# A change to a kernel

A Trainium2 kernel in raw Bass. Each change is traced through the code before it is run; then its result is given, and at the end why.

## The inputs

From the reference program:

~~~python
kernel_name = 'mk_prb_d4_jaxref_r8_e63c30'
~~~

The reference program's inputs, by name, type and shape:

~~~text
L0_attn_x: float32 [4, 1024, 128]
L0_attn_W: float32 [128, 128]
L0_attn_bias: float32 [128]
L0_ffn_W_r: float32 [128, 128]
L0_ffn_W_k: float32 [128, 128]
L0_ffn_W_v: float32 [128, 128]
L0_ffn_mu_r: float32 [128]
L0_ffn_mu_k: float32 [128]
L1_attn_qkv: float32 [128, 3, 16, 64]
L1_attn_out_w: float32 [16, 64, 128]
L1_attn_rpe_bias: float32 [16, 256]
L1_ffn_gate_w: float32 [128, 8]
L1_ffn_gate_b: float32 [8]
L1_ffn_w1: float32 [8, 128, 512]
L1_ffn_b1: float32 [8, 512]
L1_ffn_w2: float32 [8, 512, 128]
L1_ffn_b2: float32 [8, 128]
L1_ffn_ln_g: float32 [128]
L1_ffn_ln_b: float32 [128]
L2_attn_Wq: float32 [128, 128]
L2_attn_Wk: float32 [128, 128]
L2_attn_Wv: float32 [128, 128]
L2_attn_Wo: float32 [128, 128]
L2_ffn_router_w: float32 [128, 8]
L2_ffn_router_b: float32 [8]
L2_ffn_w1: float32 [8, 128, 512]
L2_ffn_b1: float32 [8, 512]
L2_ffn_w2: float32 [8, 512, 128]
L2_ffn_b2: float32 [8, 128]
L2_ffn_ow1: float32 [128, 512]
L2_ffn_ob1: float32 [512]
L2_ffn_ow2: float32 [512, 128]
L2_ffn_ob2: float32 [128]
L3_attn_conv_w: float32 [128, 1, 3]
L3_attn_maa_x: float32 [128]
L3_attn_maa_w: float32 [128]
L3_attn_maa_k: float32 [128]
L3_attn_maa_v: float32 [128]
L3_attn_maa_r: float32 [128]
L3_attn_maa_g: float32 [128]
L3_attn_maa_w1: float32 [128, 160]
L3_attn_maa_w2: float32 [5, 32, 128]
L3_attn_time_decay: float32 [128]
L3_attn_decay_w1: float32 [128, 64]
L3_attn_decay_w2: float32 [64, 128]
L3_attn_Wr: float32 [128, 128]
L3_attn_Wk: float32 [128, 128]
L3_attn_Wv: float32 [128, 128]
L3_attn_Wg: float32 [128, 128]
L3_attn_Wo: float32 [128, 128]
L3_attn_ln_w: float32 [128]
L3_attn_ln_b: float32 [128]
L3_attn_gate_w: float32 [128, 128]
L3_attn_gate_b: float32 [128]
L3_ffn_W_r: float32 [128, 128]
L3_ffn_W_k: float32 [128, 128]
L3_ffn_W_v: float32 [128, 128]
L3_ffn_mu_r: float32 [128]
L3_ffn_mu_k: float32 [128]
~~~

## The kernel

This version passes the check below. Parts that the changes do not touch are left out, as marked.

~~~python
import concourse.bass as bass
from concourse import mybir
from contextlib import ExitStack
import numpy as np
F32 = mybir.dt.float32
BF16 = mybir.dt.bfloat16
U32 = mybir.dt.uint32
I32 = mybir.dt.int32
ALU = mybir.AluOpType
ACT = mybir.ActivationFunctionType
AX = mybir.AxisListType
P = 128
B, T = 4, 1024
N = B * T
NT = N // P
TT = T // P
CH = 512
CT = CH // P
TP = T + 2
LN_EPS = 1e-5
class Phase:
    def __init__(self, nc, tag):
        self.nc, self.tag, self.ctx, self.sems = nc, tag, ExitStack(), []
    def sb(self, name, shape, dt=F32):
        return self.ctx.enter_context(self.nc.sbuf_tensor(f"{self.tag}_{name}", shape, dt))
    def ps(self, name, shape=(P, CH), dt=F32):
        return self.ctx.enter_context(self.nc.psum_tensor(f"{self.tag}_{name}", list(shape), dt))
    def sem(self, name):
        s = self.nc.alloc_semaphore(f"{self.tag}_{name}")
        self.sems.append(s)
        return s
# ... lines 32 to 35 left out
def load_columns(sp, sem, dst, src, lo=0, hi=None):
    hi = hi or src.shape[1]
    cuts = list(range(lo, hi, 2048)) + [hi]
    for a, z in zip(cuts, cuts[1:]):
        sp.dma_start(dst[:, a:z], src[:, a:z]).then_inc(sem, 16)
    return 16 * (len(cuts) - 1)
def constants(nc, G, wts, first, small, tab, late):
    ph = Phase(nc, "init")
    loaded, made = ph.sem("loaded"), ph.sem("made")
    small_in, blank, scanned, filled, cut = (ph.sem(n) for n in ("smallin", "blank", "scanned", "filled", "cut"))
# ... lines 46 to 48 left out
    SR = qstack.shape[1]
# ... lines 50 to 53 left out
    with nc.Block() as block:
        @block.sync
        def _(sp):
            lo, n = rpe
            sp.dma_start(G["WA"][0:H, lo:lo + n + 1], wts[0][0:H, lo:lo + n + 1]).then_inc(small_in, 16)
# ... lines 59 to 62 left out
        def _(pool):
# ... lines 64 to 66 left out
            pool.memset(G["ident"][:, :], 0.0).then_inc(made, 1)
# ... lines 68 to 73 left out
            pool.affine_select(out=G["ident"][:, :], in_=G["ident"][:, :], compare_op=ALU.not_equal, fill=1.0,
                               base=0, pattern=[[-1, P]], channel_multiplier=1).then_inc(made, 1)
            pool.affine_select(out=G["tri"][:, :], in_=G["tri"][:, :], compare_op=ALU.is_ge, fill=0.0,
                               base=0, pattern=[[1, P]], channel_multiplier=-1).then_inc(made, 1)
# ... lines 78 to 106 left out
def layernorm(nc, G, tag, loads=None):
    ph = Phase(nc, tag)
    X, XNT = G["X"], G["XNT"]
    stats = ph.sb("stats", [P, NT, 6])
    mean, half, sq, m2, var, sd, rstd = (ph.sb(n, [P, NT]) for n in ("mean", "half", "sq", "m2", "var", "sd", "rstd"))
    XR = G["XR"]
# ... lines 113 to 115 left out
    stats_done, mv_done, sd_done, rstd_done = (ph.sem(n) for n in ("stats", "mv", "sd", "rstd"))
    xn_dve, tr_done, out_done = (ph.sem(n) for n in ("xndve", "tr", "out"))
    def scale(engine, n):
        return engine.tensor_scalar(XR[:, n, :], X[:, n, :], mean[:, n:n + 1], rstd[:, n:n + 1], ALU.subtract, ALU.mult)
    with nc.Block() as block:
# ... lines 121 to 163 left out
        def _(act):
            def deviation(h):
                cut = slice(h * H, (h + 1) * H)
                act.wait_ge(mv_done, h + 1)
                act.activation(sd[:, cut], var[:, cut], ACT.Sqrt, bias=G["eps"][:, 0:1], scale=0.25).then_inc(sd_done, 1)
# ... lines 169 to 176 left out
        def _(pe):
            for c in range(NT // CT):
# ... lines 179 to 181 left out
                for k in range(CT):
                    ins = pe.transpose(pst[c % NB][:, k * P:(k + 1) * P], XR[:, c * CT + k, :], G["ident"][:, :])
                ins.then_inc(tr_done, 1)
    ph.end()
def channel_mix(nc, G, tag, wr, wk, wv, mu_r, mu_k, attn=None):
    ph = Phase(nc, tag)
    X, XNT = G["X"], G["XNT"]
# ... lines 189 to 199 left out
    dx_done, mixed, rk_done, sig_done, relu_done, k2_done, v_done, prod_done, delta_done, tr_done, x_done, wc_psum, wc_done = (
        ph.sem(n) for n in names)
    def tokens(c, by):
        return XNT[:, c // 2, by + c % 2 * CH:by + (c % 2 + 1) * CH]
    with nc.Block() as block:
        @block.vector
        def _(dve):
# ... lines 207 to 227 left out
            def add(c):
                dve.wait_ge(tr_done, c + 1)
                rows = X[:, c * CT:(c + 1) * CT, :]
                dve.tensor_tensor(rows, rows, pst[c % NV][:, :].rearrange("p (k d) -> p k d", k=CT), ALU.add).then_inc(x_done, 1)
# ... lines 232 to 259 left out
        def _(pe):
# ... lines 261 to 278 left out
            def turn(c):
# ... lines 280 to 283 left out
                for k in range(CT):
                    ins = pe.transpose(pst[c % NV][:, k * P:(k + 1) * P], delta[:, s, k * P:(k + 1) * P], G["ident"][:, :])
# ... lines 286 to 300 left out
def attention(nc, G, tag, wq_all, wk_all, wv_all, wo_all, tab, scale, w1, w2, trips, sp_extra, pool_extra):
    ph = Phase(nc, tag)
    X, XNT, XR = G["X"], G["XNT"], G["XR"]
    HG = 2
    D = P // HG
    first_trip, end_trip = trips
    TRIPS = end_trip - first_trip
    NG = 2 * TRIPS
    IT = NG * B
# ... lines 310 to 314 left out
    chunk_at = {key: k for k, key in enumerate(chunks)}
    turn_at = {key: k for k, key in enumerate(turns)}
# ... lines 317 to 321 left out
    PT = ph.sb("PT", [P, 4, T])
    S_low = w1.rearrange("p (n t) -> p n t", n=4)
    S_high = XR[:, :, :].rearrange("p (n k) d -> p n (k d)", n=4)
    V = [w2[:, s * T:(s + 1) * T].rearrange("p (j d) -> p j d", j=TT) for s in range(2)]
    mU = [w2[:, (2 + s) * T:(3 + s) * T] for s in range(2)]
# ... lines 327 to 330 left out
    pO = ph.ps("O")
    pP = ph.ps("P")
    zeroed, w_ok, wv_ok, wo_ok = (ph.sem(n) for n in ("zeroed", "wok", "wvok", "wook"))
    tb_in = [ph.sem(f"tbin{s}") for s in range(2)]
    q_ps, k_ps, v_ps, q_sb, k_sb, v_sb = (ph.sem(n) for n in ("qps", "kps", "vps", "qsb", "ksb", "vsb"))
    s_ps, s_sb, p_sb, r_inv, n_sb = (ph.sem(n) for n in ("sps", "ssb", "psb", "rinvs", "nsb"))
    passed_dve, passed_pool = ph.sem("passeddve"), ph.sem("passedpool")
    t_ps, t_sb_a, t_sb_d, pv_ps, o_sb, y_ps, x_sb = (
        ph.sem(n) for n in ("tps", "tsba", "tsbd", "pvps", "osb", "yps", "xsb"))
    LEAD = 3
# ... lines 341 to 361 left out
    with nc.Block() as block:
# ... lines 363 to 380 left out
        def _(pool):
            def normalise(it, i):
                at, _, i0 = ahead(it, 0, i)
                pool.wait_ge(r_inv, at * TT + i0 + 1)
# ... lines 385 to 415 left out
        def _(pe):
# ... lines 417 to 427 left out
            def evacuated(it, job):
                if job == 0:
                    pe.wait_ge(v_sb, it * 2 + 2)
                elif job in (1, 2):
                    pe.wait_ge(q_sb, it * 2 + 2 + job)
                elif job == 3:
                    pe.wait_ge(k_sb, it * 2 + 3)
                elif job == 4:
# ... lines 436 to 438 left out
            def output(it, s, j):
                if j == 0:
                    pe.wait_ge(o_sb, it * 2 + 1)
# ... lines 442 to 447 left out
            def scores(it, b, i, c):
# ... lines 449 to 454 left out
                lo, hi = span(i0, c)
                for u in range(HG):
                    k = chunk_at[i0, c, u]
                    half = slice(u * D, (u + 1) * D)
                    pe.wait_ge(s_sb, at * R + k + 1)
                    pe.matmul(pS[k % NB][:, 0:hi - lo], Qf[half, b0 % 2, i0 * P:(i0 + 1) * P], Kf[half, b0 % 2, lo:hi],
                              start=True, stop=True).then_inc(s_ps, 1)
            def turn(it, i, u):
                pe.wait_ge(n_sb, it * U + i * HG + u + 1)
                for c in range(i // CT + 1):
                    k = turn_at[i, u, c]
                    pe.wait_ge((t_sb_a, t_sb_d)[k % 2], it * HALF + k // 2 + 1)
                    lo, hi = span(i, c)
                    for j in range(lo // P, hi // P):
                        ins = pe.transpose(pT[k % 2][:, j * P - lo:(j + 1) * P - lo], soft(i, u)[:, j * P:(j + 1) * P],
                                           G["ident"][:, :])
                    ins.then_inc(t_ps, 1)
            def values(it, s, i):
# ... lines 473 to 477 left out
                if i in (0, CT):
                    pe.wait_ge(o_sb, it * 2 + i // CT + 1)
                for j in range(i + 1):
                    for u in range(HG):
                        half = slice(u * D, (u + 1) * D)
                        ins = pe.matmul(pO[half, i % CT * P:(i % CT + 1) * P], V[s][:, j, half],
                                        PT[:, i % 2 * HG + u, j * P:(j + 1) * P], start=(j == 0), stop=(j == i))
                ins.then_inc(pv_ps, 1)
            def body(g2, gp, b):
# ... lines 487 to 490 left out
                for i in range(TT):
# ... lines 492 to 506 left out
                    for c in range(2):
                        scores(it, b, i + LEAD, c)
# ... lines 509 to 514 left out
            for job in range(6):
                if job in (1, 2):
                    pe.wait_ge(q_sb, job)
                elif job in (3, 4):
                    pe.wait_ge(k_sb, job - 2)
                elif job == 5:
                    pe.wait_ge(v_sb, 1)
                project(0, 0, job)
            for i in range(LEAD):
                scores(0, 0, i, 0)
            loops(pe, body)
            pe.wait_ge(v_sb, IT * 2 + 2)
            for j in range(2):
                output(IT, 0, j)
        @block.scalar
        def _(act):
# ... lines 531 to 537 left out
            def exponentials(it, i):
                at, _, i0 = ahead(it, 0, i)
                for u in range(HG):
                    n = i0 * HG + u
                    act.wait_ge(s_sb, NB + at * R + chunk_at[i0, i0 // CT, u] + 1)
                    act.activation(soft(i0, u), soft(i0, u), ACT.Exp, bias=nmax[:, n:n + 1], scale=-1.0,
                                   accum_out=rsum[:, n:n + 1]).then_inc(p_sb, 1)
            def copies(it, i, u):
                for c in range(i // CT + 1):
                    k = turn_at[i, u, c]
                    if k % 2 == 0:
                        lo, hi = span(i, c)
                        act.wait_ge(t_ps, it * R + k + 1)
                        act.copy(PT[:, i % 2 * HG + u, lo:hi], pT[0][:, 0:hi - lo]).then_inc(t_sb_a, 1)
            def empty(it, s, c):
                act.wait_ge(pv_ps, it * TT + CT * (c + 1))
                act.copy(mU[s][:, c * CH:(c + 1) * CH], pO[:, :]).then_inc(o_sb, 1)
# ... lines 555 to 569 left out
            act.sem_inc(o_sb, 1)
# ... lines 571 to 578 left out
        def _(dve):
# ... lines 580 to 582 left out
            def bias(g2, gp, b, i, c):
# ... lines 584 to 590 left out
                L = length(i0)
                lo, hi = span(i0, c)
                first, end = L - 1 - lo, L - hi - 1
                for u in range(HG):
# ... lines 595 to 598 left out
                    start = 3.0e38
# ... lines 600 to 603 left out
                    dve.tensor_tensor_reduce(out=soft(i0, u)[:, lo:hi], in0=pS[k % NB][:, 0:hi - lo],
                                             in1=tb[:, table, u, first:(end if end >= 0 else None):-1], scale=-1.0,
                                             scalar=start, op0=ALU.add, op1=ALU.min, accum_out=peak).then_inc(s_sb, 1)
            def copies(it, i, u):
                for c in range(i // CT + 1):
                    k = turn_at[i, u, c]
                    if k % 2:
                        lo, hi = span(i, c)
                        dve.wait_ge(t_ps, it * R + k + 1)
                        dve.tensor_copy(PT[:, i % 2 * HG + u, lo:hi], pT[1][:, 0:hi - lo]).then_inc(t_sb_d, 1)
            def inverse(it, i):
                at, _, i0 = ahead(it, 0, i)
                dve.wait_ge(p_sb, at * U + i0 * HG + HG)
                dve.reciprocal(rinv[:, i0 * HG:i0 * HG + HG], rsum[:, i0 * HG:i0 * HG + HG]).then_inc(r_inv, 1)
# ... lines 618 to 622 left out
            def body(g2, gp, b):
                it = number(g2, gp, b)
                s = b % 2
                for i in range(TT):
# ... lines 627 to 633 left out
                    for c in range(2):
                        bias(g2, gp, b, i + LEAD, c)
# ... lines 636 to 639 left out
            for i in range(LEAD):
                bias(0, 0, 0, i, 0)
            inverse(0, 0)
            loops(dve, body)
            for j in range(2):
                add(IT, B - 1, j)
    ph.end()
def alibi_attention(nc, G, V9, qstack, kstack, w1, w2, ybuf, R):
    ph = Phase(nc, "a2")
    HU = V9.shape[2]
    IT = V9.shape[1]
    HW = HU // 2
    SR = qstack.shape[1]
    MR = SR - 6
    ROW = (slice(0, SR), slice(64, 64 + SR))
    NS = 3
# ... lines 656 to 666 stand in the diff
    minus, res = w2[0:ROWS, 3 * CH:3 * CH + P], w2[0:ROWS, 3 * CH + P:3 * CH + 2 * P]
    mrow = ph.sb("mrow", [ROWS, 3, P], BF16)
    OT = w2[:, CH:3 * CH].rearrange("p (c t) -> p c t", c=2)
    rinv = ph.sb("rinv", [P, 2, CT, HU])
    SB = 3
    pS = [ph.ps(f"S{i}") for i in range(SB)]
    pE = [ph.ps(f"E{i}", (P, 2, CH)) for i in range(2)]
    pO = ph.ps("O")
# ... lines 675 to 681 stand in the diff
    zeroed, consts, cleared = ph.sem("zeroed"), ph.sem("consts"), ph.sem("cleared")
# ... lines 683 to 689 stand in the diff
    ring = {}
    def take(*use):
        ring[use] = len(ring)
    for k in range(STEPS):
        for u in range(HU):
            take("s", 0, k, u)
    for k in range(LEAD):
        for u in range(HU):
            take("s", 1, k, u)
        if k == 0:
            take("m", 0)
    for it in range(IT):
        for n in range(STEPS):
# ... lines 703 to 711 stand in the diff
    take("o", IT - 1, 1)
    with nc.Block() as block:
# ... lines 714 to 728 stand in the diff
                pool.tensor_tensor(res, minus, mrow[:, 0, :], ALU.subtract).then_inc(m_part, 1)
                pool.wait_ge(m_part, it * 3 + 2)
# ... lines 731 to 742 stand in the diff
                s, h = it % NS, it * HU
                for half in range(2):
                    for dst, src in ((QS, qstack), (KS, kstack)):
                        sp.dma_start(dst[s][ROW[half], :, :], bass.AP(src.tensor, (h + half) * SR * T,
                                                                      [[T, SR], [2 * SR * T, HW], [1, T]]))\
                          .then_inc(stack_in[s], 16)
            def maxima(it):
                s = it % NS
                for a in range(3):
                    if a < 2:
                        sp.wait_ge(m_part, it * 3 + (1, 3)[a])
                    else:
                        sp.wait_ge(m_row, it + 1)
                    for half in range(2):
                        r = 64 * half + MR + a
                        sp.dma_start(QS[s][r:r + 1, :, :].rearrange("o w (t q) -> o (w t) q", t=TT),
# ... lines 759 to 762 left out
            for it in range(IT - 1):
                maxima(it + 1)
                if it + NS < IT:
                    sp.wait_ge(e_ps, (it + 1) * EQ)
                    load(it + NS)
            for s in range(NS):
                uses = len(range(s, IT, NS))
# ... lines 770 to 772 left out
        def _(pe):
            def first(it, k, pair):
# ... lines 775 to 780 left out
                for half in range(2):
                    pe.wait_ge(ring_out, at + half + 1)
                    ins = pe.matmul(pS[(at + half) % SB][:, 0:n], QS[s][ROW[half], pair, i * P:(i + 1) * P],
                                    KS[s][ROW[half], pair, c * CH:c * CH + n], start=True, stop=True)
                    ins.then_inc(ring_in, 1)
            def turn_maxima(it):
                at = ring["m", it]
                pe.wait_ge(ring_out, max(at, SB + ring["s", it, STEPS - 1, HU - 1]) + 1)
                pe.transpose(pS[at % SB][0:ROWS, 0:P], mx[:, it % NS, :, :, :].rearrange("p h w t -> p (h w t)"),
                             G["ident"][:, :]).then_inc(ring_in, 1)
            def second(it, q):
                c, j = eunits[q // 2]
                s = it % NS
                if q == 0:
# ... lines 795 to 816 stand in the diff
                at = ring["o", it, c]
                pe.wait_ge(o_sb, 2 * it + c + 1)
                pe.wait_ge(ring_out, at + 1)
                for t in range(CT):
                    ins = pe.transpose(pS[at % SB][:, t * P:(t + 1) * P], OT[:, c, t * P:(t + 1) * P], G["ident"][:, :])
# ... lines 822 to 828 stand in the diff
            for k in range(LEAD):
                for pair in range(2):
                    first(1, k, pair)
                if k == 0:
# ... lines 833 to 855 stand in the diff
            def exponentials(it, q):
# ... lines 857 to 863 stand in the diff
                    act.wait_ge(ring_in, ring["o", it - 1, c] + 1)
                act.copy(OT[:, c, :], pO[:, :]).then_inc(o_sb, 1)
            act.sem_inc(e_sb, 2)
            act.wait_ge(cleared, 1)
# ... lines 868 to 876 stand in the diff
        @block.vector
        def _(dve):
            def maximum(it, k):
                i, c = sunits[k]
                s = it % NS
                n = min((c + 1) * CH, (i + 1) * P) - c * CH
                for u in range(HU):
                    at = ring["s", it, k, u]
                    peak = mx[:, s, u % 2, u // 2, i:i + 1]
                    before = mx2[:, s, u % 2, u // 2, i - CT:i - CT + 1]
                    dve.wait_ge(ring_in, at + 1)
                    if c < i // CT:
                        dve.tensor_reduce(before, pS[at % SB][:, 0:n], AX.X, ALU.max).then_inc(ring_out, 1)
                    else:
                        if at >= 2:
                            dve.wait_ge(ring_out, SB + at - 1)
                        dve.tensor_tensor_reduce(out=masked[:, at % 2, 0:n], in0=pS[at % SB][:, 0:n], in1=maskq[:, CH - n:CH], scale=1.0,
                                                 scalar=before if c else -3.0e38, op0=ALU.add, op1=ALU.max,
                                                 accum_out=peak).then_inc(ring_out, 1)
            def rows(it):
                at = ring["m", it]
                dve.wait_ge(ring_in, at + 1)
                if it:
                    dve.wait_ge(m_row, it)
                dve.tensor_scalar(minus, pS[at % SB][0:ROWS, 0:P], -1.0, None, ALU.mult).then_inc(ring_out, 1)
            def normalise(it, c):
                at = ring["o", it, c]
                v = pS[at % SB][:, :].rearrange("p (t u d) -> p t u d", t=CT, u=HU)
                dve.wait_ge(ring_in, at + 1)
                dve.reciprocal(rinv[:, c, :, :], v[:, :, :, 8]).then_inc(r_inv, 1)
                dve.wait_ge(r_inv, 2 * it + c + 1)
# ... lines 908 to 914 stand in the diff
                maximum(1, k)
                if k == 0:
                    rows(0)
            for it in range(IT):
# ... lines 919 to 927 stand in the diff
            normalise(IT - 1, 1)
    ph.end()
def alibi_out(nc, G, wo, R):
    ph = Phase(nc, "a2o")
    X = G["X"]
    mix = G["XR"][:, :, :].rearrange("p a b -> p (a b)").rearrange("p (i t c) -> p i t c", i=4 * B, t=TT)
    rows = ph.sb("rows", [P, 2, CT, 4, 32])
    mT = ph.sb("mT", [P, 2, CH])
    pT = [ph.ps(f"T{i}") for i in range(2)]
    pY = [ph.ps(f"Y{i}") for i in range(2)]
    r_sb, t_ps, t_sb, y_ps, y_sb = (ph.sem(n) for n in ("rsb", "tps", "tsb", "yps", "ysb"))
    chunks = NT // CT
    with nc.Block() as block:
        @block.tensor
        def _(pe):
            def turn(c):
# ... lines 944 to 946 left out
                for j in range(CT):
                    ins = pe.transpose(pT[c % 2][:, j * P:(j + 1) * P],
                                       rows[:, c % 2, j, :, :].rearrange("p g d -> p (g d)"), G["ident"][:, :])
# ... lines 950 to 969 left out
        def _(dve):
            def gather(c):
                b, h = divmod(c, TT // CT)
                if c >= 2:
                    dve.wait_ge(t_ps, c - 1)
                dve.tensor_copy(rows[:, c % 2, :, :, :].rearrange("p t g d -> p g t d"),
                                mix[:, 4 * b:4 * b + 4, h * CT:(h + 1) * CT, :]).then_inc(r_sb, 1)
            gather(0)
            dve.wait_ge(R["gathered"], 16 * NT)
            for c in range(chunks):
                if c + 1 < chunks:
                    gather(c + 1)
# ... lines 982 to 985 left out
def moe_route(nc, G, gw, gb, R):
    ph = Phase(nc, "f1r")
    XNT, XR = G["XNT"], G["XR"]
    E, W, TL = 8, R["width"], R["tiles"]
# ... lines 990 to 1005 left out
    pL, pC, pD, pE = (ph.ps(n) for n in ("L", "C", "D", "E"))
    const, own, bias_sb, bias_ps, lg_ps, both_sb, cnt_ps, dif_sb, ex_sb = (
        ph.sem(n) for n in ("const", "own", "biassb", "biasps", "lgps", "bothsb", "cntps", "difsb", "exsb"))
    ends_sb, ends_ps, past_sb, eid_ps, rows_out = (
        ph.sem(n) for n in ("endssb", "endsps", "pastsb", "eidps", "rowsout"))
    flat = "p n e -> p (n e)"
    with nc.Block() as block:
        @block.sync
        def _(sp):
            sp.dma_start(R["rows"].rearrange("(n p) d -> p n d", p=P), XR[:, :, :]).then_inc(rows_out, 16)
# ... lines 1016 to 1021 left out
        def _(pool):
            pool.memset(zrows[:, :], 0.0).then_inc(const, 1)
            pool.iota(io[:, :, :], [[0, NT], [1, E]], base=0, channel_multiplier=0,
                      allow_small_or_imprecise_dtypes=True).then_inc(const, 1)
            pool.iota(steps[:, :, :], [[0, E], [P, NT]], base=0, channel_multiplier=0,
                      allow_small_or_imprecise_dtypes=True).then_inc(const, 1)
            pool.iota(tile_io[:, :], [[1, TL]], base=0, channel_multiplier=0,
# ... lines 1029 to 1032 left out
        def _(pe):
            pe.wait_ge(bias_sb, 1)
            pe.matmul(pE[:, 0:E], G["ones"][0:E, :], dg[:, :], start=True, stop=True).then_inc(bias_ps, 1)
# ... lines 1036 to 1044 left out
            for k in range(2):
                ins = pe.matmul(pE[0:E, k:k + 1], ends[:, k, :], part[:, :], start=True, stop=True)
# ... lines 1047 to 1050 left out
        def _(act):
            act.wait_ge(dif_sb, 1)
            act.activation(ex[:, :], dif[:, :], ACT.Exp).then_inc(ex_sb, 1)
        @block.vector
        def _(dve):
# ... lines 1056 to 1060 left out
            dve.tensor_scalar(dg[:, :], G["ident"][0:E, 0:E], gb, None, ALU.mult).then_inc(bias_sb, 1)
            dve.wait_ge(bias_ps, 1)
            chain(dve.tensor_copy(gbr[:, :], pE[:, 0:E]))
# ... lines 1064 to 1106 left out
            chain(dve.tensor_copy(ends_e[:, :], pE[0:E, 0:2]))
            dve.tensor_scalar(from_end[:, :], tile_io[:, :], ends_e[:, 0:1], None, ALU.is_ge).then_inc(past_sb, 1)
            chain(dve.tensor_scalar(from_first[:, :], tile_io[:, :], ends_e[:, 1:2], None, ALU.is_ge))
# ... lines 1110 to 1114 left out
def moe_tiles(nc, G, w12, b2, R):
    ph = Phase(nc, "f1t")
# ... lines 1117 to 1130 left out
    rows_in = [ph.sem(f"rowsin{k}") for k in range(BL)]
    rows_out = [ph.sem(f"rowsout{k}") for k in range(2)]
    w_ok, b_ok, x_ps, x_sb, up, gelu, down, sum_sb, y_sb, spread_ps, spread_sb = (
        ph.sem(n) for n in ("wok", "bok", "xps", "xsb", "up", "gelu", "down", "sumsb", "ysb", "spreadps", "spreadsb"))
    with nc.Block() as block:
# ... lines 1136 to 1161 left out
        def _(pe):
            def turn(t):
# ... lines 1164 to 1167 left out
                pe.transpose(pX[t % 2][:, :], xs[:, t, 0:P], G["ident"][:, :]).then_inc(x_ps, 1)
# ... lines 1169 to 1185 left out
            for half in range(2):
                for e in range(4):
                    ins = pe.matmul(pU[half][:, e * P:(e + 1) * P], G["ident"][0:8, 4 * half + e:4 * half + e + 1].to_broadcast([8, P]),
# ... lines 1189 to 1236 left out
def routing(nc, G, layer):
    W, TL = P + 1, 2 * NT + 8
    def sb(name, shape, dt):
        return layer.enter_context(nc.sbuf_tensor("f1" + name, shape, dt))
# ... lines 1241 to 1243 left out
    R["rows"] = nc.dram_tensor("f1_rows", [N, P], F32).ap()
# ... lines 1245 to 1250 left out
def dispatch(R):
    ring, ring_in, sent = R["ring"], R["ring_in"], R["sent"]
    def fetch(sp):
        for k in range(2 * NT):
            if k >= 3:
                sp.wait_ge(sent[k % 3], 16 * (k // 3))
            sp.dma_start(ring[:, k % 3, 0:P], R["rows"][k % NT * P:(k % NT + 1) * P, :]).then_inc(ring_in[k % 3], 16)
# ... lines 1258 to 1265 left out
def collect(G, R, wts):
    def fetch(sp):
        G["in2_n"] = load_columns(sp, G["in2"], G["WB"], wts[1])
    def gather(pool, k):
        c, t = divmod(k, NT)
        place = bass.IndirectOffsetOnAxis(ap=R["slot"][:, c, t:t + 1], axis=0)
        if c == 0:
            pool.indirect_dma_start(out=R["acc"][:, t, :], out_offset=None, in_=R["outs"][:, :], in_offset=place)\
                .then_inc(R["gathered"], 16)
        else:
            if t == 0:
                pool.wait_ge(R["gathered"], 16 * NT)
            pool.indirect_dma_start(out=R["acc"][:, t, :], out_offset=None, in_=R["outs"][:, :], in_offset=place,
                                    compute_op=ALU.add).then_inc(R["joined"], 16)
    return fetch, gather
def moe_join(nc, G, rows, R):
    ph = Phase(nc, "f1j")
# ... lines 1283 to 1288 left out
    rows_in, st_done, mv_done, sd_done, rs_done, sh_done, on_done, g_done, x_done = (
        ph.sem(n) for n in ("rowsin", "st", "mv", "sd", "rs", "sh", "on", "g", "x"))
    wide = [P, CT, P]
    with nc.Block() as block:
        @block.sync
        def _(sp):
            sp.dma_start(lng[:, :], bass.AP(rows.tensor, 0, [[0, P], [1, P]])).then_inc(rows_in, 16)
            sp.dma_start(lnb[:, :], bass.AP(rows.tensor, P, [[0, P], [1, P]])).then_inc(rows_in, 16)
            sp.wait_ge(rows_in, 32)
        @block.scalar
        def _(act):
            for c in range(NT // CT):
                cols = slice(c * CT, (c + 1) * CT)
                act.wait_ge(mv_done, c + 1)
                act.activation(sd[:, cols], mv[:, cols, 1], ACT.Sqrt, bias=G["eps"][:, 0:1]).then_inc(sd_done, 1)
# ... lines 1304 to 1317 left out
        def _(dve):
# ... lines 1319 to 1327 left out
            for c in range(NT // CT):
                cols = slice(c * CT, (c + 1) * CT)
# ... lines 1330 to 1342 left out
def front(nc, G, rw, rb, w1, b1, w2, b2, ow1, ob1, ow2, rows, buf, ybuf, wq, wk, wv, V9, qstack, kstack, scale, R):
    ph = Phase(nc, "f2")
    X, XNT, XR = G["X"], G["XNT"], G["XR"]
    E, FC, CAP = 8, 4, 160
# ... lines 1347 to 1350 left out
    def carve(n):
        lo, used[0] = used[0], used[0] + n
        return G["WA"][:, lo:lo + n]
# ... lines 1354 to 1367 left out
        ph.sb(n, [P, NT]) for n in ("eid", "rank", "valid", "inval", "spare", "slot", "scf", "gaf", "tmp"))
    sc_i, ga_i = ph.sb("sci", [P, NT], U32), R["place"]
    NP = 4
    parts = ph.sb("parts", [P, NP, 3, T], BF16)
# ... lines 1372 to 1375 left out
    const, zeroed, scattered, loaded, ob_in = (ph.sem(n) for n in ("const", "zeroed", "scattered", "loaded", "obin"))
    bias_sb, bias_ps, lg_ps, own, one_hot, cnt_ps, slots_done = (
        ph.sem(n) for n in ("biassb", "biasps", "lgps", "own", "onehot", "cntps", "slots"))
    o_up, o_relu, o_down, o_sum, o_add = (ph.sem(n) for n in ("oup", "orelu", "odown", "osum", "oadd"))
    v_ps, v_sb, j_ps, j_high, j_rest, j_mid, j_low = (
        ph.sem(n) for n in ("vps", "vsb", "jps", "jhigh", "jrest", "jmid", "jlow"))
    parts_out = [ph.sem(f"partsout{n}") for n in range(NP)]
    bt_ps, bt_sb, up, act_up, dve_up, down, act_down, yt_ps, yt_sb = (
        ph.sem(n) for n in ("btps", "btsb", "up", "actup", "dveup", "down", "actdown", "ytps", "ytsb"))
    SR = qstack.shape[1]
# ... lines 1386 to 1389 left out
    def job(j):
        return j // 4, j // 2 % 2, j % 2, j // 2 % NP
    def ready(group):
        return ((group[-1] + 1) * P - 1) // CAP + 1
    with nc.Block() as block:
        @block.sync
        def _(sp):
            sp.dma_start(ob2, bass.AP(rows.tensor, 2 * P, [[0, P], [1, P]])).then_inc(ob_in, 16)
# ... lines 1398 to 1401 left out
            for j in range(1, JOBS, 2):
                b, s, _, place = job(j)
                stack = (qstack, kstack)[s]
                for a in range(3):
                    sp.wait_ge((j_high, j_mid, j_low)[a], j + 1)
                    for n, pair in enumerate(PAIRS):
# ... lines 1408 to 1410 left out
            for n, group in enumerate(groups):
                sp.wait_ge(yt_sb, n + 1)
                lo, hi = group[0], group[-1] + 1
                sp.dma_start(ybuf[lo * P:hi * P, :].rearrange("(t p) d -> p t d", p=P), yr[:, lo:hi, :]).then_inc(R["stored"], 16)
            for place in range(NP):
                sp.wait_ge(parts_out[place], 16 * 6 * (JOBS // 2 // NP))
            sp.wait_ge(ob_in, 16)
        @block.gpsimd
        def _(pool):
            pool.memset(zrow, 0.0).then_inc(const, 1)
            pool.iota(io[:, :, :], [[0, NT], [1, E]], base=0, channel_multiplier=0,
                      allow_small_or_imprecise_dtypes=True).then_inc(const, 1)
            pool.iota(spare[:, :], [[P, NT]], base=SL, channel_multiplier=1,
                      allow_small_or_imprecise_dtypes=True).then_inc(const, 1)
            pool.memset(zero[:, :], 0.0).then_inc(const, 1)
            pool.memset(V9[:, :, :, :, 8:9].rearrange("p i u t d -> p (i u) t d"), 1.0).then_inc(const, 1)
# ... lines 1427 to 1550 left out
        def _(act):
# ... lines 1552 to 1563 left out
            def high(j):
                b, s, half, place = job(j)
                act.wait_ge(j_ps, j + 1)
                if j >= 2 * NP and half == 0:
                    act.wait_ge(parts_out[place], 16 * 6 * (j // 2 // NP))
# ... lines 1569 to 1595 left out
        def _(dve):
# ... lines 1597 to 1627 left out
            dve.tensor_scalar(dg[:, :], G["ident"][0:E, 0:E], rb, None, ALU.mult).then_inc(bias_sb, 1)
# ... lines 1629 to 1673 left out
            for n, group in enumerate(groups):
                lo, hi = group[0] * P, (group[-1] + 1) * P
                dve.wait_ge(bt_ps, n + 1)
                dve.tensor_copy(bT[:, lo:hi], pS[n % 2][:, 0:hi - lo]).then_inc(bt_sb, 1)
            def yrows(n):
                lo, hi = groups[n][0], groups[n][-1] + 1
                dve.wait_ge(yt_ps, n + 1)
                dve.tensor_copy(yr[:, lo:hi, :].rearrange("p t d -> p (t d)"), pS[n % 2][:, 0:(hi - lo) * P]).then_inc(yt_sb, 1)
# ... lines 1682 to 1696 left out
def wkv(nc, G, tag, w, mixer, spare, out):
    ph = Phase(nc, tag)
    X, XNT = G["X"], G["XNT"]
# ... lines 1700 to 1714 left out
    eps, centre, less = ph.sb("geps", [P, 1]), ph.sb("centre", [P, P]), ph.sb("less", [P, 1])
# ... lines 1716 to 1728 left out
    l_dx, l_mixed, l_rk, l_relu, l_k2, l_sig, l_v, l_delta, l_tr, l_x = (
        ph.sem(n) for n in ("ldx", "lmixed", "lrk", "lrelu", "lk2", "lsig", "lv", "ldelta", "ltr", "lx"))
    stored = ph.sem("stored")
    rows_out = out.rearrange("(n p) d -> p n d", p=P)
    consts, ca_sb, x5_sb, dec_sb, xv_sb, rs_sb, g1_sb, g2_sb, gn_sb, yg_sb = (
        ph.sem(n) for n in ("consts", "casb", "x5sb", "decsb", "xvsb", "rssb", "g1sb", "g2sb", "gnsb", "ygsb"))
    dx1, dx2, xv1, ln_sb, de_sb, yc_sb = (ph.sem(n) for n in ("dx1", "dx2", "xv1", "lnsb", "desb", "ycsb"))
    v_ps, kv_ps, scanned, sum_sb, sr_sb, y_ps, c_ps = (
        ph.sem(n) for n in ("vps", "kvps", "scanned", "sumsb", "srsb", "yps", "cps"))
    KINDS = ("t5a", "t5b", "gate", "m_w", "m_k", "d1", "m_v", "d2", "m_r", "k", "m_g", "r", "g", "cen", "var", "out")
    emptied = {kind: ph.sem("e" + kind.replace("_", "")) for kind in KINDS}
# ... lines 1740 to 1745 left out
        after = [(kind, b + 1) for kind in NEXT.get(v, ()) if b + 1 < B]
# ... lines 1747 to 1760 left out
    with nc.Block() as block:
# ... lines 1762 to 1782 left out
        def _(pool):
            pool.memset(eps[:, :], GN_EPS)
            pool.memset(Sb[:, :, T:T + 1], 0.0).then_inc(consts, 1)
# ... lines 1786 to 1799 left out
        def _(pe):
            def product(kind, b, h):
# ... lines 1802 to 1824 left out
                elif kind in ("d1", "k", "r", "g"):
                    name, weights, rows = {"d1": ("w", "decay_w1", 64), "k": ("k", "Wk", P), "r": ("r", "Wr", P),
# ... lines 1827 to 1836 left out
                else:
                    pe.wait_ge(gn_sb, b + 1)
                    for t in range(CT):
                        lo = h * CH + t * P
# ... lines 1841 to 1912 left out
            pe.wait_ge(consts, 3)
# ... lines 1914 to 1943 left out
        def _(act):
# ... lines 1945 to 1973 left out
            def decay(b):
                act.wait_ge(emptied["d2"], 2 * b + 2)
                act.activation(dec[b % 2][:, :], dec[b % 2][:, :], ACT.Exp, scale=-1.0).then_inc(dec_sb, 1)
            def deviation(b):
                act.wait_ge(emptied["var"], 2 * b + 2)
                act.activation(rs[:, :], rs[:, :], ACT.Exp, scale=-0.5).then_inc(rs_sb, 1)
# ... lines 1980 to 1993 left out
            act.wait_ge(consts, 3)
# ... lines 1995 to 2037 left out
        def _(dve):
# ... lines 2039 to 2073 left out
            def output(b):
                for h in range(2):
                    dve.wait_ge(c_ps, place["out", b, h] + 1)
                    lo = b * TT + h * CT
# ... lines 2078 to 2080 left out
            dve.tensor_tensor(centre[:, :], G["ident"][:, :], w["mean8"], ALU.subtract).then_inc(consts, 1)
            dve.tensor_scalar(less[:, :], w["conv_w"][:, 1:2], -1.0, None, ALU.add).then_inc(consts, 1)
# ... lines 2083 to 2090 left out
            def weighed(c):
# ... lines 2092 to 2097 left out
            def collect(c):
                rows = X[:, c * CT:(c + 1) * CT, :]
# ... lines 2100 to 2102 left out
                dve.tensor_tensor(rows, rows, high[SLOT[c]].rearrange("p (k d) -> p k d", k=CT), ALU.add).then_inc(l_x, 1)
            dve.wait_ge(consts, 3)
# ... lines 2105 to 2169 left out
def pack(inputs):
# ... lines 2171 to 2210 left out
    w2 = a["L3_attn_maa_w2"]
# ... lines 2212 to 2220 left out
    rows = np.stack([a["L1_ffn_ln_g"], a["L1_ffn_ln_b"], a["L2_ffn_ob2"]])
    return [np.ascontiguousarray(np.concatenate(c, 1)) for c in cols] + [np.ascontiguousarray(rows)], at
def build(nc, x, wts, rows, out, at, stages="0f1g23h"):
    with ExitStack() as ctx:
        def sb(name, shape, dt=F32):
            return ctx.enter_context(nc.sbuf_tensor(name, shape, dt))
        G = dict(X=sb("X", [P, NT, P]), XNT=sb("XNT", [P, B, TP]), XR=sb("XR", [P, NT, P]),
                 WA=sb("WA", [P, max(wts[0].shape[1], wts[2].shape[1])]), ident=sb("ident", [P, P]),
                 tri=sb("tri", [P, P]), ones=sb("ones", [P, P]), eps=sb("eps", [P, 1]), x_dram=x)
# ... lines 2230 to 2232 left out
        def w(name, rows=P):
            part, lo, n = at[name]
# ... lines 2235 to 2259 left out
        if "2" in stages:
            buf = nc.dram_tensor("slots", [8 * 160 + N, P], F32).ap()
            ybuf = nc.dram_tensor("slot_out", [8 * 160 + 1, P], F32).ap()
            with nc.sbuf_tensor("V9", [P, 4 * B, 4, TT, 9], F32) as V9, nc.sbuf_tensor("f2place", [P, NT], U32) as place:
# ... lines 2264 to 2271 left out
        if "3" in stages:
# ... lines 2273 to 2278 left out
            rows = G["XR"][:, :, :].rearrange("p n d -> p (n d)")
# ... lines 2280 to 2293 left out
~~~

## The check

Each version is built for the chip and then run in the instruction-level simulator with its race detector on. The run must end, and the outputs must be finite and agree with the reference within bounds. A version can fail by a data race, a semaphore race, a deadlock, NaN or inf, wrong values, a read of memory that it has not written, or a refusal by the build. The simulator fills memory that was never written with NaN and refuses most reads of bytes that still belong to an earlier tile.

## Change 1, to the kernel above

~~~diff
--- before.py
+++ after.py
@@ -656,11 +656,11 @@
     mix = G["XR"][:, :, :].rearrange("p a b -> p (a b)").rearrange("p (i t c) -> p i t c", i=IT, t=TT)
     QS = [ph.sb(f"QS{s}", [P, HW, T], BF16) for s in range(NS)]
     KS = [ph.sb(f"KS{s}", [P, HW, T], BF16) for s in range(NS)]
-    identb, maskk = (ph.sb(n, [P, P], BF16) for n in ("identb", "maskk"))
     maskq, masked = ph.sb("maskq", [P, CH]), ph.sb("masked", [P, 2, CH])
     zeros = w2[:, 0:CH]
-    NP = 4
-    PT = w1[:, 0:NP * 2 * CH].rearrange("p (s v t) -> p s v t", s=NP, v=2)
+    NP = 6
+    PT = [(w1, w2)[s // 4][:, lo:lo + 2 * CH].rearrange("p (v t) -> p v t", v=2)
+          for s, lo in enumerate([s * 2 * CH for s in range(4)] + [4 * CH + s * 2 * CH for s in range(2)])]
     mx = ph.sb("mx", [P, NS, 2, HW, TT])
     mx2 = ph.sb("mx2", [P, NS, 2, HW, CT])
     ROWS = HU * TT
@@ -675,7 +675,9 @@
     sunits = [(i, 0) for i in (3, 2, 1, 0, 4, 5, 6, 7)] + [(i, 1) for i in (7, 6, 5, 4)]
     eunits = [(c, j) for c in range(2) for j in range((c + 1) * CT)]
     STEPS = len(sunits)
+    diagonal = [j >= c * CT for c, j in eunits]
     LEAD = 6
+    LAG = 2
     EQ = STEPS * 2
     LOADS = 16 * 4
     ROW_IN = 16 * 6
@@ -683,7 +685,7 @@
     stack_in = [ph.sem(f"stackin{s}") for s in range(NS)]
     mrow_in = [ph.sem(f"mrowin{s}") for s in range(NS)]
     ring_in, ring_out, m_part, m_row = (ph.sem(n) for n in ("ringin", "ringout", "mpart", "mrow"))
-    e_ps, e_sb, weighed, o_sb, r_inv = (ph.sem(n) for n in ("eps", "esb", "weighed", "osb", "rinvs"))
+    e_ps, e_sb, cut_sb, weighed, o_sb, r_inv = (ph.sem(n) for n in ("eps", "esb", "cutsb", "weighed", "osb", "rinvs"))
     def ahead(it, n):
         at, k = (it + 2, n - LEAD) if n >= LEAD else (it + 1, n + LEAD)
         return (at, k) if at < IT else None
@@ -703,9 +705,9 @@
             if ahead(it, n):
                 for u in range(HU):
                     take("s", *ahead(it, n), u)
-            if n == 1 and it:
+            if n == LAG and it:
                 take("o", it - 1, 1)
-            if n == CT + 1:
+            if n == CT + LAG:
                 take("o", it, 0)
             if n == LEAD and it + 1 < IT:
                 take("m", it + 1)
@@ -714,15 +716,19 @@
         @block.gpsimd
         def _(pool):
             pool.memset(zeros, 0.0).then_inc(zeroed, 1)
-            pool.tensor_copy(identb[:, :], G["ident"][:, :]).then_inc(consts, 1)
             pool.memset(maskq[:, :], 0.0).then_inc(consts, 1)
-            pool.memset(maskk[:, :], 0.0).then_inc(consts, 1)
-            pool.wait_ge(consts, 3)
+            pool.wait_ge(consts, 1)
             pool.affine_select(out=maskq[:, CH - P:CH], in_=maskq[:, CH - P:CH], compare_op=ALU.is_ge, fill=-3.0e38,
                                base=0, pattern=[[-1, P]], channel_multiplier=1).then_inc(consts, 1)
-            pool.affine_select(out=maskk[:, :], in_=maskk[:, :], compare_op=ALU.is_ge, fill=-3.0e38,
-                               base=0, pattern=[[1, P]], channel_multiplier=-1).then_inc(consts, 1)
-            for it in range(IT):
+            def cut(it, n):
+                c, j = eunits[n]
+                off = j * P - c * CH
+                for q in range(2 * n, 2 * n + 2):
+                    block = PT[q % NP][:, :, off:off + P]
+                    pool.wait_ge(e_sb, it * EQ + q + 3)
+                    pool.affine_select(out=block, in_=block, compare_op=ALU.is_ge, fill=0.0, base=0,
+                                       pattern=[[0, 2], [1, P]], channel_multiplier=-1).then_inc(cut_sb, 1)
+            def maximum_rows(it):
                 pool.wait_ge(ring_out, SB + ring["m", it] + 1)
                 pool.tensor_copy(mrow[:, 0, :], minus).then_inc(m_part, 1)
                 pool.wait_ge(m_part, it * 3 + 1)
@@ -731,12 +737,22 @@
                 pool.tensor_copy(mrow[:, 1, :], res).then_inc(m_part, 1)
                 pool.wait_ge(m_part, it * 3 + 3)
                 pool.tensor_tensor(mrow[:, 2, :], res, mrow[:, 1, :], ALU.subtract).then_inc(m_row, 1)
+            def gather(it):
                 if it == 0:
                     pool.wait_ge(R["stored"], 16 * R["stores"])
                 for t in range(it * NT // IT, (it + 1) * NT // IT):
                     place = bass.IndirectOffsetOnAxis(ap=R["place"][:, t:t + 1], axis=0)
                     pool.indirect_dma_start(out=G["X"][:, t, :], out_offset=None, in_=ybuf[:, :], in_offset=place,
                                             compute_op=ALU.add).then_inc(R["gathered"], 16)
+            maximum_rows(0)
+            for it in range(IT):
+                for n in range(STEPS):
+                    if diagonal[n]:
+                        cut(it, n)
+                    if n == CT:
+                        gather(it)
+                    if n == LEAD and it + 1 < IT:
+                        maximum_rows(it + 1)
         @block.sync
         def _(sp):
             def load(it):
@@ -795,22 +811,21 @@
                     pe.wait_ge(mrow_in[s], (it // NS + 1) * ROW_IN)
                 pe.wait_ge(e_sb, it * EQ + q + 1)
                 off = max(0, j * P - c * CH)
-                diag = j >= c * CT
                 for half in range(2):
                     ins = pe.matmul(pE[q % 2][:, half, off:CH], KS[s][ROW[half], q % 2, j * P:(j + 1) * P],
-                                    QS[s][ROW[half], q % 2, c * CH + off:(c + 1) * CH], start=True, stop=not diag)
-                if diag:
-                    for half in range(2):
-                        ins = pe.matmul(pE[q % 2][:, half, off:off + P], identb[:, :], maskk[:, :], start=False, stop=True)
+                                    QS[s][ROW[half], q % 2, c * CH + off:(c + 1) * CH], start=True, stop=True)
                 ins.then_inc(e_ps, 1)
             def weigh(it, n):
                 c, j = eunits[n]
                 if j == 0 and it + c:
                     pe.wait_ge(o_sb, 2 * it + c)
-                pe.wait_ge(e_sb, it * EQ + 2 * n + 4)
+                if diagonal[n]:
+                    pe.wait_ge(cut_sb, 2 * (it * sum(diagonal) + sum(diagonal[:n + 1])))
+                else:
+                    pe.wait_ge(e_sb, it * EQ + 2 * n + 4)
                 off = max(0, j * P - c * CH)
                 for u in range(HU):
-                    ins = pe.matmul(pO[32 * u:32 * u + 9, off:CH], V9[:, it, u, j, :], PT[:, (2 * n + u // 2) % NP, u % 2, off:CH],
+                    ins = pe.matmul(pO[32 * u:32 * u + 9, off:CH], V9[:, it, u, j, :], PT[(2 * n + u // 2) % NP][:, u % 2, off:CH],
                                     start=(j == 0), stop=(j == (c + 1) * CT - 1))
                 ins.then_inc(weighed, 1)
             def turn_out(it, c):
@@ -822,7 +837,6 @@
                 ins.then_inc(ring_in, 1)
             pe.wait_ge(zeroed, 1)
             pe.matmul(pO[:, :], zeros[:, 0:P], zeros, start=True, stop=True).then_inc(cleared, 1)
-            pe.wait_ge(consts, 5)
             for k in range(STEPS):
                 for pair in range(2):
                     first(0, k, pair)
@@ -833,23 +847,24 @@
                     turn_maxima(0)
             for it in range(IT):
                 for n in range(STEPS):
+                    if n >= LAG:
+                        weigh(it, n - LAG)
+                    elif it:
+                        weigh(it - 1, n + STEPS - LAG)
                     second(it, 2 * n)
                     if ahead(it, n):
                         first(*ahead(it, n), 0)
                     second(it, 2 * n + 1)
-                    if n:
-                        weigh(it, n - 1)
-                    elif it:
-                        weigh(it - 1, STEPS - 1)
                     if ahead(it, n):
                         first(*ahead(it, n), 1)
-                    if n == 1 and it:
+                    if n == LAG and it:
                         turn_out(it - 1, 1)
-                    if n == CT + 1:
+                    if n == CT + LAG:
                         turn_out(it, 0)
                     if n == LEAD and it + 1 < IT:
                         turn_maxima(it + 1)
-            weigh(IT - 1, STEPS - 1)
+            for n in range(STEPS - LAG, STEPS):
+                weigh(IT - 1, n)
             turn_out(IT - 1, 1)
         @block.scalar
         def _(act):
@@ -857,7 +872,7 @@
                 c, j = eunits[q // 2]
                 off = max(0, j * P - c * CH)
                 act.wait_ge(e_ps, it * EQ + q + 1)
-                act.activation(PT[:, q % NP, :, off:CH], pE[q % 2][:, :, off:CH], ACT.Exp).then_inc(e_sb, 1)
+                act.activation(PT[q % NP][:, :, off:CH], pE[q % 2][:, :, off:CH], ACT.Exp).then_inc(e_sb, 1)
             def empty(it, c):
                 act.wait_ge(weighed, it * STEPS + (CT, STEPS)[c])
                 if it:
@@ -868,9 +883,9 @@
             for it in range(IT):
                 for n in range(STEPS):
                     exponentials(it, 2 * n)
-                    if n == 0 and it:
+                    if n == LAG - 1 and it:
                         empty(it - 1, 1)
-                    if n == CT:
+                    if n == CT + LAG - 1:
                         empty(it, 0)
                     exponentials(it, 2 * n + 1)
             empty(IT - 1, 1)
@@ -908,7 +923,7 @@
                 dve.tensor_tensor(mix[:, it, c * CT:(c + 1) * CT, :].rearrange("p t (u d) -> p t u d", u=HU), v[:, :, :, 0:8],
                                   rinv[:, c, :, :].unsqueeze(3).to_broadcast([P, CT, HU, 8]), ALU.mult).then_inc(ring_out, 1)
             dve.sem_inc(ring_out, SB)
-            dve.wait_ge(consts, 5)
+            dve.wait_ge(consts, 2)
             for k in range(STEPS):
                 maximum(0, k)
             for k in range(LEAD):
@@ -919,9 +934,9 @@
                 for n in range(STEPS):
                     if ahead(it, n):
                         maximum(*ahead(it, n))
-                    if n == 1 and it:
+                    if n == LAG and it:
                         normalise(it - 1, 1)
-                    if n == CT + 1:
+                    if n == CT + LAG:
                         normalise(it, 0)
                     if n == LEAD and it + 1 < IT:
                         rows(it + 1)
~~~

### Trace

1. The hunks, in order.
 - Setup: `identb` and `maskk` go; `NP` goes 4 to 6; `PT` becomes a list of six views, four in `w1`, two in `w2` from column 2048.
 - Constants: `diagonal` and `LAG = 2` are added; semaphore `cut_sb` is added.
 - Ring: the "o" entries move from n == 1 and CT + 1 to n == 2 and CT + 2.
 - Pool: three constant instructions go; `cut`, `maximum_rows` and `gather` are interleaved over n.
 - PE: `second` loses its mask matmuls; `weigh` waits for `cut_sb` on diagonal units and runs two steps late, ahead of `second`; the wait for `consts` 5 goes.
 - ACT: `PT` is indexed as a list; `empty` moves to n == 1 and n == 5.
 - DVE: waits `consts` 2; `normalise` moves to n == 2 and n == 6.

2. Buffer overlap. Slots 0 to 3 are `w1` columns 0..4095. Slot 4 is `w2` 2048..3071, slot 5 is 3072..4095. In `w2`, `zeros` takes 0..511, `OT` 512..1535, `minus` 1536..1663, `res` 1664..1791. Nothing printed meets 2048 and above. `attention` slices its own `w2` argument up to 4*T = 4096; the alibi call and its `w2` are left out, so the width here is not visible. SBUF shrinks by two bf16 [P, P] tiles, so space is no question.

3. Constants. The pool now increments `consts` by the `maskq` memset, waits 1, and increments once more by `affine_select`. Total 2, and DVE waits 2. The PE wait guarded only `identb` and `maskk`, which it no longer reads. Closed.

4. Are the units right? `eunits` has n 0..3 as c=0, j=0..3, all diagonal; n 4..11 as c=1, j=0..7, diagonal from n=8. So `sum(diagonal)` is 8, and each diagonal n makes two `cut_sb` increments, 16 per `it`. For it=0, n=0 `weigh` waits 2; n=3 waits 8; n=8 waits 10; n=11 waits 16; it=1, n=0 waits 18. The pool makes them in that order. Could a later cut complete before an earlier one? By the Trainium skill's GPSIMD page an instruction completes when all eight cores are done; each core takes the next only after its own share, so completion follows order. Closed.

5. Does `cut` follow the exponential? ACT starts `e_sb` at 2, so exp(it, q) brings it to it*24 + q + 3. `pool.wait_ge(e_sb, it * EQ + q + 3)` is exactly that. EQ = 24 is a multiple of 6, so slot `q % NP` agrees between iterations. The block `off:off + P` has keys on partitions and queries on the free axis; `pattern=[[0, 2], [1, P]]` with multiplier -1 gives t - p, kept when >= 0. That is key not after query, what `maskk` kept. Both pair halves are covered by step 0, count 2. The operand is SBUF, legal for the pool, fp32 in place on each core's own partitions.

6. Slot reuse. Is exp(it, 2n) able to overwrite a slot still being read? Its slot was used by q - 6, unit n - 3. PE issues `weigh(it, n - 2)` before `second(it, 2n)`, and the TensorE page says matmuls complete in program order. The `e_ps` increment awaited by ACT therefore follows weigh n - 3. At the wrap, exp(1, 0) reuses slot 0 from q=18, unit 9; PE at it=1, n=0 runs weigh(0, 10) first, and weigh 9 was at it=0, n=11. That weigh in turn waited for the cut of unit 9. Closed on both readers.

7. PSUM `pE`. `second` still waits `it * EQ + q + 1`, meaning exp q - 2 is done on the same bank pair. `start=True, stop=True` in separate halves, each [CH] fp32, one bank each. The pool touches only SBUF. Closed.

8. `pO` across groups. weigh(it, 4) runs at PE n=6 and waits `o_sb` 2*it + 1. `empty(it, 0)` on ACT at n=5 waits `weighed` it*12 + 4, given by weigh(it, 3) at PE n=5, ahead of `second(it, 10)`. ACT reaches empty after exp 10. No cycle. At it=1, weigh(1, 0) at n=2 waits `o_sb` 2; `empty(0, 1)` sits at n=1, waits `weighed` 12, given by weigh(0, 11) at PE it=1, n=1. Closed. At the tail PE runs weigh(15, 10) and weigh(15, 11), ACT runs `empty(IT - 1, 1)`, and PE turns it out.

9. Ring order. At n=2, PE issues its two `first` calls, then `turn_out(it-1, 1)`; `take` and DVE list the same. At n=6: `first`, `turn_out(it, 0)`, `turn_maxima(it + 1)`; DVE does `maximum`, `normalise(it, 0)`, `rows(it + 1)`. The enumeration matches. `OT` half c is rewritten only after the ring entry of `it - 1`, which step n=2 or n=6 of an earlier pass has already issued. Closed.

10. Pool order as a deadlock? Before the loop `maximum_rows(0)` runs, which needs only the PE prologue and DVE. At n=4 `gather(it)` waits only `R["stored"]` from the front phase, at it=0. At n=6 `maximum_rows(it + 1)` waits for `rows(it + 1)`, which needs `turn_maxima` at PE n=6. PE by then has needed weigh(it, 4), a non-diagonal unit, and cuts 0..3, which the pool did earlier. Then cut 8 follows, needed by weigh 8 at PE n=10. No cycle. `second(it + 1, 0)` waits `mrow_in`, fed by that same pool call. All 16 gathers still come, NT in total, for `alibi_out`.

11. `mrow` reuse: `maximum_rows(it + 1)` overwrites `mrow` after the ring entry m(it + 1). PE reached it only after `second(it, 0)` passed the `mrow_in` wait, so the DMAs out of `mrow` had landed. Closed.

12. Values before the cut. The future keys of a diagonal block are now exponentiated unmasked, while the row maximum covers only keys up to the query. Can the result overflow? With positional terms carried linearly by the stacked rows, a future key gains slope times distance, up to 127 positions. There are 16 heads (IT/B = 4 groups of HU = 4). A slope near 0.7 would give about 89, past the fp32 limit of about 88.7; 0.5 would give about 64. The slopes are in lines left out. An inf there would be overwritten by `fill=0.0`, a selection and not a product, before `weigh` reads it, so the output stays finite; only a check on intermediate values would object. This stays open as a possibility.

13. Weighing. Waits, slots, ring order and mask direction all close. What is left is the unseen width of `w2` and the exponential of future keys, neither of which the printed lines turn into a failure. The riskiest new access is the pool's in-place write of `PT`, closed by `pe.wait_ge(cut_sb, ...)` in `weigh` and by PE order before the next `second`. The forecast is a pass, with overflow in the unmasked exponentials as the main danger.

Verdict before the run: it passes the check (chance of passing: 66 in 100).

### Result

The version produced NaN or inf.

~~~text
NonfiniteError: dt.float32@a2_E0_set:[[1024, 128], [1, 1024]]_acted has 5 nonfinite elements, 0.003814697265625%
~~~

## Trying a fix

Step 12 found it: `E0_set` is `pE[0]`, `_acted` the result of `activation(..., ACT.Exp)` on it, and the 5 nonfinite elements fit its 0.7 slope near distance 127. A constant negative exponent bias supplies headroom; the ratio in `normalise` cancels it, and `cut` stays.

~~~diff
--- before.py
+++ after.py
@@ -658,4 +658,5 @@
     KS = [ph.sb(f"KS{s}", [P, HW, T], BF16) for s in range(NS)]
     maskq, masked = ph.sb("maskq", [P, CH]), ph.sb("masked", [P, 2, CH])
+    shift = ph.sb("shift", [P, 1])
     zeros = w2[:, 0:CH]
     NP = 6
@@ -717,6 +718,7 @@
         def _(pool):
             pool.memset(zeros, 0.0).then_inc(zeroed, 1)
+            pool.memset(shift[:, :], -40.0).then_inc(consts, 1)
             pool.memset(maskq[:, :], 0.0).then_inc(consts, 1)
-            pool.wait_ge(consts, 1)
+            pool.wait_ge(consts, 2)
             pool.affine_select(out=maskq[:, CH - P:CH], in_=maskq[:, CH - P:CH], compare_op=ALU.is_ge, fill=-3.0e38,
                                base=0, pattern=[[-1, P]], channel_multiplier=1).then_inc(consts, 1)
@@ -873,5 +875,6 @@
                 off = max(0, j * P - c * CH)
                 act.wait_ge(e_ps, it * EQ + q + 1)
-                act.activation(PT[q % NP][:, :, off:CH], pE[q % 2][:, :, off:CH], ACT.Exp).then_inc(e_sb, 1)
+                act.activation(PT[q % NP][:, :, off:CH], pE[q % 2][:, :, off:CH], ACT.Exp,
+                               bias=shift[:, 0:1]).then_inc(e_sb, 1)
             def empty(it, c):
                 act.wait_ge(weighed, it * STEPS + (CT, STEPS)[c])
@@ -881,4 +884,5 @@
             act.sem_inc(e_sb, 2)
             act.wait_ge(cleared, 1)
+            act.wait_ge(consts, 3)
             for it in range(IT):
                 for n in range(STEPS):
@@ -924,5 +928,5 @@
                                   rinv[:, c, :, :].unsqueeze(3).to_broadcast([P, CT, HU, 8]), ALU.mult).then_inc(ring_out, 1)
             dve.sem_inc(ring_out, SB)
-            dve.wait_ge(consts, 2)
+            dve.wait_ge(consts, 3)
             for k in range(STEPS):
                 maximum(0, k)
~~~

The bias of -40 moves the overflow limit from about 88.7 to 128.7, above 127 times 0.71 plus a moderate score difference. The row maximum gives about 4e-18, well inside fp32, and column 8 of `V9` carries the same factor. `consts` now totals 3, awaited by DVE and ACT. The tile costs one column where two bf16 tiles went. The risk left is a fault hidden behind this one, such as a `w2` overlap. Chance of passing: 83 in 100.

The patched version passed the check.

The run confirms that a lower exponent removes the nonfinite values and that no second fault was hidden; the patched version was not run on a chip. The patch cures the overflow and keeps every part of the change. It gives up range at the low end. It moves the limit but does not bound a future key's exponent, so that 128.7 is enough is shown only for the scores of this run. The slope of 0.7 or 0.71 was a guess at left-out lines, and the message gives neither the distance nor the slope of the 5 elements.

## Why change 1 failed

The rule that decides is the check's demand for finite values, applied to the activation's result and not to the outputs alone. `maximum` adds `maskq` before it takes the row maximum, so nothing bounds a future key's exponent. Before the change the `identb` and `maskk` matmuls added -3.0e38 to those scores in PSUM, and the exponential gave 0.

A chip would likely be unharmed (not run): `weigh` waits for `cut_sb`, and the selection replaces the inf before it can meet `V9`, whose ones column also forms the denominator.

The trace in hindsight. Step 12 reached the cause and then set it aside with "only a check on intermediate values would object". That clause is true as it stands; the mistake was to treat this check as one that does not look there. Step 13's forecast of a pass was wrong. The slopes are in left-out lines, so the overflow could not be computed, but nothing printed excluded it. The check lists NaN or inf beside wrong values, and the message shows that it looks at the activation's result.

The slope estimate considered position alone, and the content part of the score can add to it. No printed line kept the exponent below the limit, and that missing bound should have weighed more in the forecast.

The other counts hold on recount: `cut_sb` 16 per `it`, `consts` total 2, ring order and slot reuse. Step 2's open question on the width of `w2` is no fault: the patched version keeps the same six-slot `PT` and passes.

To carry over. When a causal mask moves from before an exponential to after it, check that every exponent taken, those of the elements to be masked included, stays below the overflow limit; here inf in the intermediate result fails the check even though a later selection overwrites it.
